# A change to a kernel

A Trainium2 kernel in raw Bass. Each change is traced through the code before it is run; then its result is given, and at the end why.

## The inputs

From the reference program:

~~~python
kernel_name = 'mk_prb_d1_jaxref_r4_38b7f1'
~~~

The reference program's inputs, by name, type and shape:

~~~text
L0_attn_x: float32 [2, 2048, 256]
L0_attn_time_decay: float32 [256]
L0_attn_time_first: float32 [256]
L0_attn_key_w: float32 [256, 256]
L0_attn_value_w: float32 [256, 256]
L0_attn_recep_w: float32 [256, 256]
L0_attn_out_w: float32 [256, 256]
L0_ffn_gate_w: float32 [8, 256]
L0_ffn_gate_b: float32 [8]
L0_ffn_w1: float32 [8, 256, 256]
L0_ffn_b1: float32 [8, 256]
L0_ffn_w3: float32 [8, 256, 256]
L0_ffn_b3: float32 [8, 256]
L0_ffn_w2: float32 [8, 256, 256]
L0_ffn_b2: float32 [8, 256]
L0_ffn_ws1: float32 [512, 256]
L0_ffn_bs1: float32 [512]
L0_ffn_ws3: float32 [512, 256]
L0_ffn_bs3: float32 [512]
L0_ffn_ws2: float32 [256, 512]
L0_ffn_bs2: float32 [256]
~~~

## The kernel

This version passes the check below. Parts that the changes do not touch are left out, as marked.

~~~python
from contextlib import ExitStack
import concourse.bass as bass
from concourse import mybir
F32 = mybir.dt.float32
F32R = mybir.dt.float32r
BF16 = mybir.dt.bfloat16
I32 = mybir.dt.int32
ALU = mybir.AluOpType
ACT = mybir.ActivationFunctionType
AX_X = mybir.AxisListType.X
ds = bass.ds
P = 128
B, T, C = 2, 2048, 256
TOK = B * T
E, TOPK = 8, 2
FF, SF = 256, 512
KC = C // P
KS = SF // P
TIMES = 256
STEP = B * TIMES
NSTEP = T // TIMES
Q = STEP // P
NT = TOK // P
HALF = TIMES // P
WALL = 2 * FF + C
# ... lines 26 to 31 stand in the diff
BATCH = 8
class At:
# ... lines 34 to 41 left out
    def uses(self, bufs):
        assert self.n % bufs == 0
        return self.u * (self.n // bufs) + self.r // bufs
    def buf(self, bufs):
        return self.r % bufs
def at_least(eng, sem, value):
    if isinstance(value, int) and value <= 0:
        return
    eng.wait_ge(sem, value)
class Own:
    def __init__(self, eng, sem):
        self.eng, self.sem, self.n = eng, sem, 0
    def mark(self, ins):
        ins.then_inc(self.sem, 1)
        self.n += 1
    def wait(self):
        self.eng.wait_ge(self.sem, self.n)
    def link(self, ins):
        self.mark(ins)
        self.wait()
class OwnIn:
    def __init__(self, eng, sem, at, per, done=0):
        self.eng, self.sem, self.base, self.per, self.n = eng, sem, at.i * per + done, per, 0
    def mark(self, ins):
        ins.then_inc(self.sem, 1)
        self.n += 1
    def wait(self):
        self.eng.wait_ge(self.sem, self.base + self.n)
    def link(self, ins):
        self.mark(ins)
# ... lines 72 to 78 stand in the diff
    nw_d = nc.dram_tensor("first_rows", (2 * E, 2 * FF), F32, kind="Internal").ap()
    y_d = nc.dram_tensor("expert_rows", (TILES * P, C), F32, kind="Internal").ap()
    with ExitStack() as kept:
        def sb(name, shape, dt, stack=kept, side=None):
            return stack.enter_context(nc.sbuf_tensor(name, shape, dt, side=side))
        ident = sb("ident", [P, P], F32)
        slots = sb("slots", [P, TOPK, NT], I32)
        gates = sb("gates", [P, TOPK, NT], F32)
        tile_tok = sb("tile_tok", [P, TILES], I32)
        tile_exp = sb("tile_exp", [P, TILES], I32)
        vec_tf = sb("vec_tf", [P, KC], F32)
        vec_td = sb("vec_td", [P, KC], F32)
        y_stored = [kept.enter_context(nc.semaphore(f"y_stored{b}")) for b in range(2)]
        coef_stored = kept.enter_context(nc.semaphore("coef_stored"))
        with ExitStack() as experts:
            y = [sb(f"y{b}", [P, 2, C], F32, experts, "right") for b in range(2)]
# ... lines 95 to 105 stand in the diff
            vr_hi, vr_lo = (sb(f"vr_{s}", [P, KC, 2 * C], F32R) for s in ("hi", "lo"))
            col0 = sb("col0", [P, KC, STEP], F32)
            col_hi0 = sb("col_hi0", [P, KC, STEP], F32R)
# ... lines 109 to 128 stand in the diff
                route_sync(sp)
                experts_sync(sp)
# ... lines 131 to 146 left out
            @block.vector
            def _(dve):
# ... lines 149 to 156 stand in the diff
        def bank(name, shape):
            return ctx.enter_context(nc.psum_tensor(name, shape, F32))
        def sem(name):
            return kept.enter_context(nc.semaphore(name))
        NX = 4
# ... lines 162 to 173 left out
        std = [sb(f"std{b}", [P, Q], F32) for b in range(2)]
        rstd = [sb(f"rstd{b}", [P, Q], F32) for b in range(2)]
        gw = sb("gw", [P, KC, E], F32)
        gb = sb("gb", [E, 1], F32)
        gated = [sb(f"gated{b}", [P, STEP], F32) for b in range(2)]
# ... lines 179 to 190 stand in the diff
        lane_i = sb("lane_i", [P, P], I32)
        lane = sb("lane", [P, P], F32)
        desc_i = sb("desc_i", [P, E], I32)
        desc = sb("desc", [P, E], F32)
        logits = sb("logits", [P, NT, E], F32)
        score = maps[0][:].rearrange("p (j e) -> p j e", e=E)
# ... lines 197 to 201 left out
        mask = sb("mask", [P, E, NT], BF16)
# ... lines 203 to 231 left out
        s_small = sem("s_small")
# ... lines 233 to 253 left out
        s_Lg = sem("s_Lg")
        s_LT = sem("s_LT")
# ... lines 256 to 266 stand in the diff
        s_mask = sem("s_mask")
        s_cnt = sem("s_cnt")
# ... lines 269 to 273 left out
        s_tok = sem("s_tok")
# ... lines 275 to 279 left out
        def sync(sp):
# ... lines 281 to 286 left out
            def load_w(i):
                at_least(sp, s_wlo, i - NW + 1)
                sp.dma_start(w_raw[i % NW], wv[ds(i, 1)].rearrange("o p n -> p (o n)")).then_inc(s_w[i % NW], 16)
            load_x(At(0, 0, NSTEP))
            sp.dma_start(gw[:], gate_w).then_inc(s_small, 16)
# ... lines 292 to 298 stand in the diff
                    sp.wait_ge(s_negz, 1)
                    sp.dma_start(w_neg[0:E, :], w_first).then_inc(s_negl, 16)
            for i in range(SOON):
                load_w(i)
            def step(a):
# ... lines 304 to 306 left out
                for b in range(B):
                    sp.dma_start(xnv[ds(a.i, 1), :, b, :, :].rearrange("o p h c -> p (o h) c"),
                                 xn[a.buf(2)][:, b * HALF:(b + 1) * HALF, 1:C + 1]
                                 ).then_inc(s_xout[a.buf(2)], 16)
# ... lines 311 to 319 left out
            for b in range(2):
                sp.wait_ge(s_xout[b], NSTEP // 2 * 32)
                load_w(SOON + NX + b)
            sp.wait_ge(s_L, NSTEP)
            for b in range(2):
                sp.wait_ge(s_Tout[b], NSTEP // 2 * 16)
# ... lines 326 to 338 stand in the diff
            own.n += 1
            nc.gpsimd.memset(w_neg[:], 0.0).then_inc(s_negz, 1)
            own.mark(nc.gpsimd.memset(ident[:], 0.0))
            own.wait()
            nc.gpsimd.affine_select(out=ident[:], in_=ident[:], compare_op=ALU.not_equal, fill=1.0,
                                    base=0, pattern=[[-1, P]], channel_multiplier=1).then_inc(s_const, 1)
            nc.gpsimd.affine_select(out=before_f[:], in_=ones_f[:], compare_op=ALU.is_gt, fill=0.0,
                                    base=0, pattern=[[1, P]], channel_multiplier=-1).then_inc(s_const, 1)
            nc.gpsimd.iota(lane_i[:], pattern=[[1, P]], base=0, channel_multiplier=0).then_inc(s_const, 1)
            nc.gpsimd.iota(base_i[:].rearrange("p (i b h) -> p i b h", b=B, h=HALF),
                           pattern=[[TIMES, NSTEP], [T, B], [P, HALF]], base=0,
                           channel_multiplier=0).then_inc(s_const, 1)
            nc.gpsimd.iota(row_i[:], pattern=[[0, 1]], base=0, channel_multiplier=1).then_inc(s_const, 1)
# ... lines 352 to 360 stand in the diff
            pool.dma_start(nw_d, w_neg[:]).then_inc(s_negd, 16)
            pool.wait_ge(s_negd, 16)
            pool.wait_ge(s_row1, 1)
            for i in range(E * KC):
# ... lines 365 to 367 left out
                pool.sem_inc(s_lgo, 1)
                pool.indirect_dma_start(
# ... lines 370 to 375 stand in the diff
                nc.scalar.activation(std[a.buf(2)][:], var[a.buf(2)][:], ACT.Sqrt).then_inc(s_std, 1)
            def logit(a):
                act.wait_ge(s_L, a.i + 1)
                at_least(act, s_LT, a.i - 1)
                nc.scalar.activation(gated[a.buf(2)][0:E, :], ps_G[a.buf(2)][:], ACT.Identity, bias=gb[:]
                                     ).then_inc(s_Lg, 1)
            def step(a, more=True, first=False):
# ... lines 383 to 385 left out
                at_least(act, s_Tout[a.buf(2)], a.uses(2) * 16)
                at_least(act, s_L, a.i - 1)
                nc.scalar.activation(xT[a.buf(2)][:, 0, :], ps_T[a.buf(2)][0][:], ACT.Copy)
                nc.scalar.activation(xT[a.buf(2)][:, 1, :], ps_T[a.buf(2)][1][:], ACT.Copy
# ... lines 390 to 401 stand in the diff
            step(At(0, 0, NSTEP), first=True)
            for i in range(1, NSTEP - 2):
# ... lines 404 to 407 left out
            def exps(n, first_step, last_step):
                t = slice(first_step * Q, last_step * Q)
                act.wait_ge(s_shift, n + 1)
                nc.scalar.activation(score[:, t], work[:, t], ACT.Exp).then_inc(s_exp, 1)
# ... lines 412 to 428 left out
        def tensor(pe):
            def turn(a):
# ... lines 431 to 436 left out
                mm.then_inc(s_T, 1)
            def gate(a):
                pe.wait_ge(s_xT, a.i + 1)
                at_least(pe, s_Lg, a.i - 1)
                for k in range(KC):
                    mm = nc.tensor.matmul(ps_G[a.buf(2)][:], gw[:, k, :], xT[a.buf(2)][:, k, :],
                                          start=(k == 0), stop=(k == KC - 1))
                mm.then_inc(s_L, 1)
            def back(a):
                pe.wait_ge(s_Lg, a.i + 1)
                at_least(pe, s_Lc, a.i - 1)
                for q in range(Q):
                    mm = nc.tensor.transpose(ps_L[a.buf(2)][:, q, :], gated[a.buf(2)][:, q * P:(q + 1) * P],
# ... lines 450 to 456 stand in the diff
                if 0 < i <= NSTEP:
# ... lines 458 to 460 left out
            pe.wait_ge(s_mask, 3)
# ... lines 462 to 465 left out
            for n in range(PAIRS // BATCH):
# ... lines 467 to 474 left out
                mm.then_inc(s_hotmm, 1)
        def vector(dve):
# ... lines 477 to 483 left out
            nc.vector.tensor_scalar(off127[:], row[:], float(P - 1), float(E), ALU.is_ge, ALU.mult
                                    ).then_inc(s_off, 1)
            dve.wait_ge(s_off, 1)
            nc.vector.tensor_scalar(row_of1[:], lane[:, 0:E], off127[:], None, ALU.add).then_inc(s_row1, 1)
# ... lines 488 to 495 stand in the diff
            nc.vector.memset(keep[:, :, 0:1], 0.0)
            PER = 2
            def measure(a):
                own = OwnIn(dve, s_stat, a, PER)
                dve.wait_ge(s_xin[a.buf(NX)], (a.uses(NX) + 1) * 32)
                for q in range(Q):
                    ins = nc.vector.bn_stats(stats[a.buf(2)][:, q, :], xin[a.buf(NX)][:, q, :])
                own.link(ins)
                dve.sem_inc(s_go, 1)
                for q in range(Q):
                    ins = nc.vector.bn_aggr(mv[a.buf(2)][:, q, :], stats[a.buf(2)][:, q, :])
# ... lines 507 to 511 left out
            def norm(a):
# ... lines 513 to 518 left out
                for q in range(Q):
                    ins = nc.vector.tensor_scalar(xn[a.buf(2)][:, q, 0:C], xin[a.buf(NX)][:, q, :],
                                                  mv[a.buf(2)][:, q, 0:1], rstd[a.buf(2)][:, q:q + 1],
                                                  ALU.subtract, ALU.mult)
                ins.then_inc(s_xn, 1)
# ... lines 524 to 533 stand in the diff
                nc.vector.tensor_tensor(lo, w_raw[i % NW], hi.bitcast(F32), ALU.subtract).then_inc(s_wlo, 1)
# ... lines 535 to 612 left out
            for n in range(PAIRS // BATCH):
# ... lines 614 to 632 left out
                nc.vector.tensor_tensor(hot_in[n % 2][:], part_b[:, 1, sl][:, None, :].broadcast_to([P, P, BATCH]),
                                        lane_b[:], ALU.is_equal).then_inc(s_hot, 1)
                dve.wait_ge(s_hott, n + 1)
                tj = n * BATCH % NT
                nc.vector.tensor_tensor(hot_tok[n % 2][:, 1], hot_tile[n % 2][:],
                                        base_b[:, tj:tj + BATCH][:, None, :].broadcast_to([P, TILES, BATCH]),
                                        ALU.mult).then_inc(s_hotd, 1)
# ... lines 640 to 642 left out
            own.link(nc.vector.tensor_copy(tok_f[:], ps_tok[:, 0, :]))
# ... lines 644 to 652 stand in the diff
        def bank(name, shape):
# ... lines 654 to 661 stand in the diff
        x_lo = [sb(f"x_lo{b}", [P, 2, KC, P], F32R) for b in range(2)]
        act1 = sb("act1", [P, 2, FF], F32)
        hid = sb("hid", [P, 2, FF], F32)
        h_hi = [sb(f"h_hi{b}", [P, 2, KC, P], F32R) for b in range(2)]
        h_lo = [sb(f"h_lo{b}", [P, 2, KC, P], F32R) for b in range(2)]
# ... lines 667 to 670 left out
        one = sb("one", [P, 1], F32)
        feed = sb("feed", [P, KC], F32)
        dif = raw_vr[:].rearrange("p k n -> p (k n)").rearrange("p (n k t) -> p n k t", n=2, k=KC)
        decay = sb("decay_t", [P, KC, PIECE], F32)
# ... lines 675 to 680 left out
        ps_y = [bank(f"ps_y{b}", [P, 2, C]) for b in range(2)]
# ... lines 682 to 691 left out
        c_hlo = sem("c_hlo")
# ... lines 693 to 698 stand in the diff
        c_wlo = sem("c_wlo")
# ... lines 700 to 715 left out
        def sync(sp):
# ... lines 717 to 721 left out
            def store_decay(v):
                sp.wait_ge(t_exp, v + 1)
                sp.dma_start(tab_d[v:v + 1, :, 0:1].rearrange("o p n k t -> p (o n k t)"),
                             decay[:].rearrange("p k t -> p (k t)")).then_inc(t_est, 16)
# ... lines 726 to 729 left out
            sp.wait_ge(s_tok, 1)
            for a in range(DUOS + 1):
# ... lines 732 to 736 left out
                if r == (2 if v == NPIECE else 3) and 0 < v <= NPIECE:
# ... lines 738 to 743 stand in the diff
                if a == 4 * LAST_V + 4:
                    assert (LAST_V - 1) % 2 == 0
                    sp.wait_ge(coef_stored, LAST_V * 16)
                    sp.dma_start(col0[:].rearrange("p k n -> p (k n)"), columns).then_inc(c_col, 16)
            sp.wait_ge(t_est, NPIECE * 16)
            sp.wait_ge(c_ld, len(loads) * 16)
        def gpsimd(pool):
# ... lines 751 to 759 left out
            def denominator(v):
# ... lines 761 to 766 left out
                own.link(nc.gpsimd.tensor_tensor(den[:], den[:], f[:, 1], ALU.add))
                own.close()
                nc.gpsimd.tensor_scalar(den[:], den[:], 1e-6, 2.0, ALU.add, ALU.mult).then_inc(t_den, 1)
            def factors(v):
                f = firsts[v % 2]
# ... lines 772 to 777 stand in the diff
                nc.gpsimd.tensor_tensor(lo[:], raw[:], hi[:].bitcast(F32), ALU.subtract).then_inc(c_wlo, 1)
            pool.wait_ge(s_tok, 1)
            for b in range(2):
                pool.wait_ge(s_xout[b], NSTEP // 2 * 32)
# ... lines 782 to 784 left out
            for a in range(DUOS):
# ... lines 786 to 791 stand in the diff
                    factors(v - 1)
                if r == 3 and v < NPIECE:
                    denominator(v)
            cut(1, col)
        def tensor(pe):
            def experts(a):
# ... lines 798 to 808 left out
            def three(out, hi, lo, e, cols, last):
                for k in range(KC):
                    for n, (x, w) in enumerate([(hi, w_hi), (hi, w_lo), (lo, w_hi)]):
                        mm = nc.tensor.matmul(out, x[:, k, :],
                                              w[:, ds(e, 1), k, cols].rearrange("p o n -> p (o n)"),
                                              start=(k == 0 and n == 0), stop=(last and k == KC - 1 and n == 2))
                return mm
            def up(a, es):
                pe.wait_ge(c_xlo, a + 1)
                at_least(pe, c_h, a - 1)
                for t in range(tiles(a)):
                    mm = three(ps_g[a % 2][:, t, :], x_hi[a % 2][:, t], x_lo[a % 2][:, t], es[t],
                               slice(0, 2 * FF), True)
                mm.then_inc(c_g, 1)
            def turn_h(a):
                pe.wait_ge(c_h, a + 1)
                at_least(pe, c_hlo, a)
                for t in range(tiles(a)):
                    for k in range(KC):
                        mm = nc.tensor.transpose(ps_h[:, t, k, :], hid[:, t, k * P:(k + 1) * P], ident[:])
# ... lines 829 to 845 stand in the diff
            up(0, es[0])
            turn_x(2)
            es[1] = experts(1)
            up(1, es[1])
# ... lines 850 to 860 left out
        def scalar(act):
# ... lines 862 to 886 left out
            def halves(v):
# ... lines 888 to 894 left out
                nc.scalar.activation(decay[:], dif[:, 1], ACT.Relu).then_inc(t_sides, 1)
            def exps(v):
                f = firsts[v % 2]
                act.wait_ge(t_sides, v + 1)
                nc.scalar.activation(decay[:], decay[:], ACT.Exp, scale=-1.0).then_inc(t_exp, 1)
                if v == 0:
                    act.wait_ge(t_feed, 2)
                for c in range(KC):
# ... lines 903 to 908 stand in the diff
            silu(0)
            cut_x(2)
            for a in range(DUOS):
# ... lines 912 to 917 left out
                if a > 0:
# ... lines 919 to 924 stand in the diff
                if a == DUOS - 2:
                    act.wait_ge(c_col, 16)
                    nc.scalar.activation(col[1][:], col0[:], ACT.Copy).then_inc(c_whi, 1)
            result(DUOS - 1)
        def vector(dve):
            def cut_x(a):
# ... lines 931 to 935 left out
                nc.vector.tensor_tensor(x_lo[a % 2][:, 0:n], ps_x[:, 0:n], x_hi[a % 2][:, 0:n].bitcast(F32),
                                        ALU.subtract).then_inc(c_xlo, 1)
# ... lines 938 to 972 left out
            def scan_b(v):
# ... lines 974 to 978 left out
                for c in range(KC):
                    ins = nc.vector.tensor_tensor_scan(out=s_b[:, c, 1:PIECE + 1], data0=decay[:, c, :],
                                                       data1=one[:].broadcast_to([P, PIECE]), initial=s_b[:, c, 0:1],
                                                       op0=ALU.mult, op1=ALU.add)
                ins.then_inc(t_bb, 1)
            def invert(v, i):
                c, h = divmod(i, 2)
                part = den[:, c, h * (PIECE // 2):(h + 1) * (PIECE // 2)]
                dve.wait_ge(t_den, v + 1)
# ... lines 988 to 994 stand in the diff
            nc.vector.memset(s_p[:, :, 0:1], -10000.0)
            nc.vector.tensor_scalar(grow[:], vec_td[:], 0.0, None, ALU.max).then_inc(t_own, 1)
            dve.wait_ge(t_own, 1)
            nc.vector.tensor_scalar(feed[:], vec_td[:], -10000.0, None, ALU.add).then_inc(t_feed, 1)
            dve.wait_ge(t_feed, 1)
            nc.vector.tensor_scalar(feed[:], feed[:], 10000.0, 0.0, ALU.add, ALU.min).then_inc(t_feed, 1)
# ... lines 1001 to 1007 left out
            for a in range(DUOS):
# ... lines 1009 to 1022 left out
                if r == 2:
                    if v < NPIECE:
                        scan_b(v)
                    if 0 < v < NPIECE:
# ... lines 1027 to 1035 stand in the diff
        def bank(name, shape):
            return ctx.enter_context(nc.psum_tensor(name, shape, F32))
        def sem(name):
            return kept.enter_context(nc.semaphore(name))
# ... lines 1040 to 1043 left out
        xT = [col0, sb("col1", [P, KC, STEP], F32)]
        x_hi = [col_hi0, sb("col_hi1", [P, KC, STEP], F32R)]
        x_lo = [col_lo0, sb("col_lo1", [P, KC, STEP], F32R)]
        res = [sb(f"res{b}", [P, Q, C], F32) for b in range(2)]
# ... lines 1048 to 1053 stand in the diff
        th = sb("th", [P, KC, B, TIMES], F32)
        rw = sb("rw", [P, KC, B, TIMES], F32)
# ... lines 1056 to 1063 left out
        ps_w = [bank(f"ps_w{b}", [P, STEP]) for b in range(4)]
        b_xT = [sem(f"b_xT{b}") for b in range(2)]
        b_res = [sem(f"b_res{b}") for b in range(2)]
# ... lines 1067 to 1070 left out
        b_go = sem("b_go")
        b_whi = sem("b_whi")
# ... lines 1073 to 1079 stand in the diff
        b_rw = sem("b_rw")
        b_ahi = sem("b_ahi")
# ... lines 1082 to 1087 left out
        b_slo = sem("b_slo")
        b_o = sem("b_o")
# ... lines 1090 to 1096 stand in the diff
        LAST = At(NSTEP // 2 - 1, 1, 2)
        def steps(eng, body):
# ... lines 1099 to 1145 left out
        def gpsimd(pool):
            def gather(a):
                at_least(pool, b_slot, a.i * TOPK - TOPK)
                nc.gpsimd.tensor_copy(picked[a.buf(2)][:], slots[:, :, ds(a.i * Q, Q)]).then_inc(b_idx, 1)
                pool.wait_ge(b_idx, a.i + 1)
                pool.sem_inc(b_go, 1)
                for k in range(TOPK):
                    for q in range(Q):
                        pool.indirect_dma_start(
                            out=yg[a.buf(2)][:, k, q, :], out_offset=None, in_=y_d[:, :],
                            in_offset=bass.IndirectOffsetOnAxis(ap=picked[a.buf(2)][:, k, q:q + 1], axis=0)
                        ).then_inc(b_gath[a.buf(2)], 16)
            def cut(a):
                pool.wait_ge(b_xhi, a.i)
# ... lines 1160 to 1177 stand in the diff
                nc.tensor.matmul(out, w_hi, x_hi, start=start, stop=False)
                nc.tensor.matmul(out, w_hi, x_lo, start=False, stop=False)
                return nc.tensor.matmul(out, w_lo, x_hi, start=False, stop=stop)
            def columns(out, hi, lo, n0, xh, xl):
                for k in range(KC):
                    mm = three(out, hi[:, k, n0:n0 + P], lo[:, k, n0:n0 + P], xh[:, k, :], xl[:, k, :],
                               k == 0, k == KC - 1)
                return mm
            def values(a):
# ... lines 1187 to 1192 left out
                for m in range(KC):
                    mm = columns(ps_r[:, m, :], vr_hi, vr_lo, C + m * P, x_hi[a.buf(2)], x_lo[a.buf(2)])
                mm.then_inc(b_r, 1)
            def shared(a):
                for m in range(KS):
# ... lines 1198 to 1201 left out
                    columns(ps_w[m % 2 * 2][:], s13_hi, s13_lo, m * P, x_hi[a.buf(2)], x_lo[a.buf(2)])
                    columns(ps_w[m % 2 * 2 + 1][:], s13_hi, s13_lo, SF + m * P, x_hi[a.buf(2)],
# ... lines 1204 to 1215 stand in the diff
                    pe.wait_ge(b_h, a.i * KS + KS - 1)
                    for q in range(early):
# ... lines 1218 to 1223 left out
                for q in range(Q):
                    if q < early:
                        mm = hidden(q, KS - 1)
# ... lines 1227 to 1235 left out
            def step(a, first, left):
                values(a)
                if first:
                    pe.wait_ge(e_yc, DUOS)
                    pe.wait_ge(b_wlo, 1)
                else:
                    outputs(a.plus(-1))
                shared(a)
# ... lines 1244 to 1249 stand in the diff
            def cut_x(a):
                act.wait_ge(b_xT[a.buf(2)], (a.uses(2) + a.buf(2)) * 16)
                at_least(act, b_z, a.i * KS - KS)
                nc.scalar.activation(x_hi[a.buf(2)][:], xT[a.buf(2)][:], ACT.Copy).then_inc(b_xhi, 1)
# ... lines 1254 to 1294 left out
        def vector(dve):
# ... lines 1296 to 1322 left out
            def receive(a):
                dve.wait_ge(b_tanh, a.i + 1)
                at_least(dve, b_ahi, a.i)
                nc.vector.scalar_tensor_tensor(
                    out=rw[:].rearrange("p k b t -> p (k b t)"), in0=th[:].rearrange("p k b t -> p (k b t)"),
                    scalar=1.0, in1=part_a[:].rearrange("p k b t -> p (k b t)"), op0=ALU.add, op1=ALU.mult
                ).then_inc(b_rw, 1)
# ... lines 1330 to 1336 stand in the diff
                for q in (g % 2 * 2, g % 2 * 2 + 1):
                    ins = nc.vector.scalar_tensor_tensor(
                        out=res[buf][:, q, :], in0=yg[buf][:, k, q, :],
                        scalar=gates[:, k, ds(a.i * Q + q, 1)], in1=res[buf][:, q, :],
                        op0=ALU.mult, op1=ALU.add)
                if g % 2:
                    ins.then_inc(b_slot, 1)
            def add_outputs(a, q0=0, q1=Q):
                dve.wait_ge(b_slot, a.i * TOPK + TOPK)
                for q in range(q0, q1):
                    dve.wait_ge(b_o, a.i * Q + q + 1)
# ... lines 1348 to 1403 left out
def kernel(**inputs):
# ... lines 1405 to 1407 left out
    def get(name):
        return np.asarray(inputs[name])
# ... lines 1410 to 1415 left out
    bias = np.concatenate([get("L0_ffn_b1"), get("L0_ffn_b3")], axis=1)
    arrays = {
        "x": get("L0_attn_x"),
        "decay": by_partition(get("L0_attn_time_decay")),
        "first": by_partition(get("L0_attn_time_first")),
        "wvr": np.concatenate([cols("L0_attn_value_w"), cols("L0_attn_recep_w")], axis=1),
        "wo": cols("L0_attn_out_w"),
        "gate_w": by_partition(cols("L0_ffn_gate_w")),
# ... lines 1424 to 1435 stand in the diff
    args = [nc.dram_tensor(k, v.shape, mybir.dt.from_np(v.dtype), kind="ExternalInput").ap()
            for k, v in arrays.items()]
    out = nc.dram_tensor("out", _OUT, F32, kind="ExternalOutput").ap()
    build(nc, *args, out)
    r = run(nc, [arrays], core_ids=[0])
    return r.results[0]["out"]
~~~

## The check

Each version is built for the chip and then run in the instruction-level simulator with its race detector on. The run must end, and the outputs must be finite and agree with the reference within bounds. A version can fail by a data race, a semaphore race, a deadlock, NaN or inf, wrong values, a read of memory that it has not written, or a refusal by the build. The simulator fills memory that was never written with NaN and refuses most reads of bytes that still belong to an earlier tile. The race detector takes semaphore waits and drains, with what follows from them, as order. Queue order serves between TensorE's matmuls and transposes, except in the row-tile case below; on another engine it does not order a compute instruction's write after an earlier compute instruction's read, whatever the distance. It also counts as data races, when nothing orders them, two engines on one PSUM bank and 32-partition quadrant, reads included; two matmuls from different row tiles of one tiling mode into one bank and quadrant; and two Pool instructions in which different Q7 cores both read or both write the same 16 partitions, the cores being counted from each operand's start partition. A wait on an engine's compute instruction covers its earlier compute instructions. Most reads of SBUF or PSUM bytes last written under another tensor's name are refused, padding included.

## Change 1, to the kernel above

~~~diff
--- before.py
+++ after.py
@@ -26,6 +26,7 @@
 TILES = TOK * TOPK // P + E - 1
 DUOS = -(-TILES // 2)
 EPS = 1e-5
+TERMS = 32
 PIECE = 256
 NPIECE = T // PIECE
 PAIRS = TOPK * NT
@@ -72,7 +73,7 @@
         self.wait()
     def close(self):
         assert self.n == self.per, (self.n, self.per)
-def build(nc, x, decay, first, wvr, wo, gate_w, gate_b, w_all, w_first, b_all, ws13, bs1, bs3, ws2, bs2, out):
+def build(nc, x, decay, first, wvr, wo, gate_w, gate_b, w_all, w_first, b_all, ws13, bs1, bs3, ws2, out):
     xn_d = nc.dram_tensor("xn_rows", (TOK, C), F32, kind="Internal").ap()
     xT_d = nc.dram_tensor("xn_columns", (P, NSTEP, KC * STEP), F32, kind="Internal").ap()
     tab_d = nc.dram_tensor("mix_tables", (T // PIECE, P, 3, KC, PIECE), F32, kind="Internal").ap()
@@ -95,11 +96,10 @@
             firsts1 = sb("firsts1", [P, 2, KC, PIECE], F32, experts, "right")
             w_hi = sb("w_hi", [P, E, KC, WALL], F32R, experts, "right")
             w_lo = sb("w_lo", [P, E, KC, WALL], F32R, experts, "right")
-            bias_hl = sb("bias_hl", [P, E, C], F32R, experts, "right")
-            ones2 = sb("ones2", [P, P], F32R, experts, "right")
+            terms = sb("terms", [P, NT, TERMS], F32, experts, "right")
             route_sync, route_gpsimd, route_tensor, route_scalar, route_vector, placed = route(
-                nc, kept, x, first, decay, vec_tf, vec_td, gate_w, gate_b, w_all, w_first, nw_d, b_all, xn_d, xT_d, ident, slots, gates,
-                  tile_tok, tile_exp, w_hi, w_lo, bias_hl, ones2)
+                nc, kept, x, first, decay, vec_tf, vec_td, gate_w, gate_b, w_all, w_first, nw_d, xn_d, xT_d, ident, slots, gates,
+                  tile_tok, tile_exp, w_hi, w_lo, terms)
             raw_s13 = sb("raw_s13", [P, KC, 2 * SF], F32)
             raw_s2 = sb("raw_s2", [P, KS, C], F32)
             raw_o = sb("raw_o", [P, KC, C], F32)
@@ -109,20 +109,22 @@
             col_lo0 = sb("col_lo0", [P, KC, STEP], F32R)
             vec_b1 = sb("vec_b1", [P, KS], F32)
             vec_b3 = sb("vec_b3", [P, KS], F32)
-            row_b2 = sb("row_b2", [P, C], F32)
+            rows = sb("rows", [P, Q, C], F32)
+            gT = sb("gT", [P, NSTEP, P], F32R)
+            rows_b = sb("rows_b", [P, Q, C], F32R)
             raw_vr = sb("raw_vr", [P, KC, 2 * C], F32, experts, "right")
+            rows_hi = sb("rows_hi", [P, Q, C], F32R, experts, "right")
             experts_sync, experts_gpsimd, experts_tensor, experts_scalar, experts_vector, over = run_experts(
                 nc, kept, placed, xn_d, y_d, y, y_stored, firsts1, coef_stored, tab_d, vec_tf, vec_td, ident, tile_tok, tile_exp, w_hi, w_lo,
-                        bias_hl, ones2, (raw_vr, vr_hi, vr_lo), (col0, col_hi0, col_lo0),
+                        terms, (rows, rows_hi, gT, rows_b), (raw_vr, vr_hi, vr_lo), (col0, col_hi0, col_lo0),
                         [(vec_b1[:], bs1), (vec_b3[:], bs3),
                          (raw_s13[:], ws13.rearrange("(k p) n -> p k n", p=P)),
                          (raw_o[:], wo.rearrange("(k p) n -> p k n", p=P)),
-                         (raw_s2[:], ws2.rearrange("(k p) n -> p k n", p=P)),
-                         (row_b2[:], bs2.rearrange("(a n) -> a n", a=1).broadcast_to([P, C]))],
+                         (raw_s2[:], ws2.rearrange("(k p) n -> p k n", p=P))], b_all,
                         wvr.rearrange("(k p) n -> p k n", p=P), xT_d[:, 0, :])
         mix_sync, mix_gpsimd, mix_tensor, mix_scalar, mix_vector = mix(
             nc, kept, over, x, xT_d, y_d, y_stored, coef_stored, tab_d, out, slots, gates, vr_hi, vr_lo, raw_s13, raw_o, raw_s2,
-            col0, col_hi0, col_lo0, vec_b1, vec_b3, row_b2)
+            col0, col_hi0, col_lo0, vec_b1, vec_b3, gT, rows_b)
         with nc.Block() as block:
             @block.sync
             def _(sp):
@@ -149,8 +151,8 @@
                 route_vector(dve)
                 experts_vector(dve)
                 mix_vector(dve)
-def route(nc, kept, x, first, decay, vec_tf, vec_td, gate_w, gate_b, w_all, w_first, nw_d, b_all, xn_d, xT_d, ident, slots, gates,
-          tile_tok, tile_exp, w_hi, w_lo, bias_hl, ones2):
+def route(nc, kept, x, first, decay, vec_tf, vec_td, gate_w, gate_b, w_all, w_first, nw_d, xn_d, xT_d, ident, slots, gates,
+          tile_tok, tile_exp, w_hi, w_lo, terms):
     with ExitStack() as ctx:
         def sb(name, shape, dt):
             return ctx.enter_context(nc.sbuf_tensor(name, shape, dt))
@@ -179,12 +181,9 @@
         w_neg = sb("w_neg", [2 * E, 2 * FF], F32)
         off127 = sb("off127", [P, 1], F32)
         row_of1 = sb("row_of1", [P, E], I32)
-        BR = E * C // P
-        b_raw = sb("b_raw", [P, BR], F32)
-        b_hi = sb("b_hi", [P, BR], F32R)
-        b_lo = sb("b_lo", [P, BR], F32R)
         ones_f = sb("ones_f", [P, P], F32)
-        pick2 = sb("pick2", [P, P], F32)
+        dense = sb("dense", [P, NT, E], F32)
+        dense_hi = sb("dense_hi", [P, NT, E], F32R)
         before_f = sb("before_f", [P, P], F32)
         ones = sb("ones", [P, P], BF16)
         before = sb("before", [P, P], BF16)
@@ -256,11 +255,7 @@
         s_Lc = sem("s_Lc")
         s_xout = [sem(f"s_xout{b}") for b in range(2)]
         s_Tout = [sem(f"s_Tout{b}") for b in range(2)]
-        s_bzero = sem("s_bzero")
-        s_bhi = sem("s_bhi")
-        s_blo = sem("s_blo")
-        s_bias = sem("s_bias")
-        s_two = sem("s_two")
+        s_terms = sem("s_terms")
         s_dve = sem("s_dve")
         s_shift = sem("s_shift")
         s_exp = sem("s_exp")
@@ -292,7 +287,6 @@
             sp.dma_start(gb[:], gate_b.rearrange("(n a) -> n a", a=1)).then_inc(s_small, 16)
             sp.dma_start(vec_tf[:], first).then_inc(s_small, 16)
             sp.dma_start(vec_td[:], decay).then_inc(s_small, 16)
-            sp.dma_start(b_raw[:], b_all.rearrange("(p r) -> p r", p=P)).then_inc(s_small, 16)
             for i in range(1, NX):
                 load_x(At(0, i, NSTEP))
                 if i == 1:
@@ -326,13 +320,6 @@
                 load_w(SOON + NX + 2 + b)
             for i in range(NW, E * KC):
                 load_w(i)
-            sp.wait_ge(s_bhi, 1)
-            sp.wait_ge(s_blo, 1)
-            sp.wait_ge(s_bzero, NSTEP)
-            bias = bias_hl[:].rearrange("h e n -> h (e n)").bitcast(F32)
-            sp.dma_start(bias[0:1, :].rearrange("o (p r) -> o p r", p=P), b_hi[:].bitcast(F32)).then_inc(s_bias, 16)
-            sp.dma_start(bias[1:2, :].rearrange("o (p r) -> o p r", p=P), b_lo[:].bitcast(F32)).then_inc(s_bias, 16)
-            sp.wait_ge(s_bias, 32)
         def gpsimd(pool):
             own = Own(pool, s_pool)
             nc.gpsimd.memset(ones_f[:], 1.0).then_inc(s_pool, 1)
@@ -352,9 +339,9 @@
             nc.gpsimd.iota(desc_i[:], pattern=[[-1, E]], base=E, channel_multiplier=0).then_inc(s_const, 1)
             for b in range(2):
                 nc.gpsimd.memset(gated[b][:], 0.0).then_inc(s_const, 1)
-            nc.gpsimd.memset(pick2[:], 0.0).then_inc(s_two, 1)
-            pool.wait_ge(s_two, 1)
-            nc.gpsimd.memset(pick2[0:2, :], 1.0).then_inc(s_two, 1)
+            nc.gpsimd.memset(terms[:], 0.0).then_inc(s_terms, 1)
+            pool.wait_ge(s_terms, 1)
+            nc.gpsimd.memset(terms[:, :, 3 * E:3 * E + 2], 1.0).then_inc(s_terms, 1)
             pool.wait_ge(s_negl, 16)
             nc.gpsimd.tensor_scalar(w_neg[:], w_neg[:], -1.0, None, ALU.mult).then_inc(s_neg, 1)
             pool.wait_ge(s_neg, 1)
@@ -370,6 +357,16 @@
                     out=w_raw[i % NW][:, 0:2 * FF], out_offset=None, in_=nw_d,
                     in_offset=bass.IndirectOffsetOnAxis(ap=index, axis=0), compute_op=ALU.add
                 ).then_inc(s_less[i % NW], 16)
+            pool.wait_ge(s_mask, 3)
+            nc.gpsimd.tensor_tensor(dense[:], score, mask[:].rearrange("p e j -> p j e"), ALU.mult
+                                    ).then_inc(s_terms, 1)
+            pool.wait_ge(s_terms, 3)
+            nc.gpsimd.tensor_copy(dense_hi[:], dense[:]).then_inc(s_terms, 1)
+            pool.wait_ge(s_terms, 4)
+            nc.gpsimd.tensor_tensor(terms[:, :, E:2 * E], dense[:], dense_hi[:].bitcast(F32), ALU.subtract)
+            for n in (0, 2):
+                ins = nc.gpsimd.tensor_copy(terms[:, :, n * E:(n + 1) * E], dense_hi[:].bitcast(F32))
+            ins.then_inc(s_terms, 1)
         def scalar(act):
             def root(a):
                 act.wait_ge(s_var, a.i + 1)
@@ -390,12 +387,10 @@
                                      ).then_inc(s_xT, 1)
                 if not first:
                     logit(a.plus(-1))
-                nc.scalar.activation(bias_hl[:, a.i, :].bitcast(F32), ident[:, 0:1].broadcast_to([P, C]),
-                                     ACT.Copy, scale=0.0).then_inc(s_bzero, 1)
             def split(i):
                 act.wait_ge(s_less[i % NW], (i // NW + 1) * 16)
                 nc.scalar.activation(w_parts[0][:, i, :], w_raw[i % NW], ACT.Copy).then_inc(s_whi, 1)
-            act.wait_ge(s_small, 80)
+            act.wait_ge(s_small, 64)
             act.wait_ge(s_const, 8)
             assert E == NSTEP
             root(At(0, 0, NSTEP))
@@ -450,7 +445,7 @@
                                              ident[:])
                 mm.then_inc(s_LT, 1)
             pe.wait_ge(s_const, 6)
-            pe.wait_ge(s_small, 80)
+            pe.wait_ge(s_small, 64)
             for i in range(NSTEP + 2):
                 if i < NSTEP:
                     turn(At(0, i, NSTEP))
@@ -488,8 +483,6 @@
             nc.vector.tensor_copy(ones[:], ones_f[:])
             for b in range(2):
                 nc.vector.memset(xn[b][:, :, C:C + 1], 1.0)
-            dve.wait_ge(s_two, 2)
-            nc.vector.tensor_copy(ones2[:], pick2[:])
             nc.vector.memset(keep[:], 1.0)
             nc.vector.tensor_copy(before[:], before_f[:]).then_inc(s_mask, 1)
             dve.wait_ge(s_mask, 1)
@@ -524,10 +517,6 @@
             def take(a):
                 dve.wait_ge(s_LT, a.i + 1)
                 nc.vector.tensor_copy(logits[:, ds(a.i * Q, Q), :], ps_L[a.buf(2)][:, :, 0:E]).then_inc(s_Lc, 1)
-            dve.wait_ge(s_small, 80)
-            nc.vector.tensor_copy(b_hi[:], b_raw[:]).then_inc(s_bhi, 1)
-            dve.wait_ge(s_bhi, 1)
-            nc.vector.tensor_tensor(b_lo[:], b_raw[:], b_hi[:].bitcast(F32), ALU.subtract).then_inc(s_blo, 1)
             def split(i):
                 dve.wait_ge(s_whi, i + 1)
                 hi, lo = (w[:, i, :] for w in w_parts)
@@ -644,9 +633,9 @@
             own.link(nc.vector.tensor_tensor(tok_f[:], ps_tok[:, 1, :], tok_f[:], ALU.add))
             nc.vector.tensor_scalar(tile_tok[:], tok_f[:], 0.0, float(TOK - 1), ALU.max, ALU.min
                                     ).then_inc(s_tok, 1)
-        return sync, gpsimd, tensor, scalar, vector, (s_tok, s_xout, s_bias)
+        return sync, gpsimd, tensor, scalar, vector, (s_tok, s_xout, s_terms)
 def run_experts(nc, kept, placed, xn_d, y_d, y, y_stored, firsts1, coef_stored, tab_d, vec_tf, vec_td, ident, tile_tok, tile_exp,
-                w_hi, w_lo, bias_hl, ones2, vr, col, loads, wvr, columns):
+                w_hi, w_lo, terms, bias, vr, col, loads, b_all, wvr, columns):
     with ExitStack() as ctx:
         def sb(name, shape, dt):
             return ctx.enter_context(nc.sbuf_tensor(name, shape, dt))
@@ -654,8 +643,11 @@
             return ctx.enter_context(nc.psum_tensor(name, shape, F32))
         def sem(name):
             return kept.enter_context(nc.semaphore(name))
-        s_tok, s_xout, s_bias = placed
+        s_tok, s_xout, s_terms = placed
         raw_vr, col0 = vr[0], col[0]
+        rows, rows_hi, gT, rows_b = bias
+        row32 = sb("row32", [P, 1], I32)
+        is_lo = sb("is_lo", [P, 3], F32)
         NG = 4
         xg = [sb(f"xg{b}", [P, 2, C], F32) for b in range(NG)]
         x_hi = [sb(f"x_hi{b}", [P, 2, KC, P], F32R) for b in range(2)]
@@ -693,6 +685,16 @@
         c_y = sem("c_y")
         c_yc = sem("c_yc")
         c_ld = sem("c_ld")
+        c_turn = sem("c_turn")
+        c_gT = sem("c_gT")
+        c_zero = sem("c_zero")
+        c_rows = sem("c_rows")
+        c_rhi = sem("c_rhi")
+        c_iota = sem("c_iota")
+        c_mask = sem("c_mask")
+        c_own = sem("c_own")
+        c_rowsb = sem("c_rowsb")
+        A_ZERO, A_ROWS, A_HI, A_LO = 6, 8, 14, 16
         c_vr = sem("c_vr")
         c_col = sem("c_col")
         c_whi = sem("c_whi")
@@ -738,6 +740,10 @@
                     store_coef(v - 1)
                 if 0 < a <= len(loads):
                     sp.dma_start(*loads[a - 1]).then_inc(c_ld, 16)
+                if a == A_ROWS:
+                    sp.wait_ge(c_zero, 1)
+                    for q in range(Q):
+                        sp.dma_start(rows[TERMS * q:TERMS * q + 3 * E + 2, q, :], b_all).then_inc(c_rows, 16)
                 if a == 4 * LAST_V + 1:
                     sp.wait_ge(t_sides, NPIECE)
                     sp.dma_start(raw_vr[:], wvr).then_inc(c_vr, 16)
@@ -772,6 +778,14 @@
                 pool.wait_ge(t_rec, v + 1)
                 nc.gpsimd.tensor_tensor(f, f, den[:, None].broadcast_to([P, 2, KC, PIECE]),
                                         ALU.mult).then_inc(t_coef, 1)
+            def low_rows():
+                pool.wait_ge(c_rhi, 1)
+                pool.wait_ge(c_mask, 4)
+                nc.gpsimd.tensor_scalar(rows[:], rows[:], is_lo[:, 1:2], None, ALU.mult)
+                nc.gpsimd.tensor_scalar(rows_hi[:], rows_hi[:].bitcast(F32), is_lo[:, 2:3], None, ALU.mult
+                                        ).then_inc(c_own, 1)
+                pool.wait_ge(c_own, 1)
+                nc.gpsimd.tensor_tensor(rows_b[:], rows[:], rows_hi[:].bitcast(F32), ALU.add).then_inc(c_rowsb, 1)
             def cut(n, parts):
                 raw, hi, lo = parts
                 pool.wait_ge(c_whi, n + 1)
@@ -786,6 +800,11 @@
                 v, r = divmod(a, 4)
                 if a + AHEAD < DUOS:
                     gather(a + AHEAD)
+                if a == A_ZERO:
+                    nc.gpsimd.memset(rows[:], 0.0).then_inc(c_zero, 1)
+                    nc.gpsimd.iota(row32[:], pattern=[[0, 1]], base=0, channel_multiplier=1).then_inc(c_iota, 1)
+                if a == A_LO:
+                    low_rows()
                 if r == 1 and v == NPIECE:
                     cut(0, vr)
                 if r == (1 if v == NPIECE else 2) and 0 < v <= NPIECE:
@@ -829,17 +848,21 @@
                 mm.then_inc(c_th, 1)
             def down(a, es):
                 pe.wait_ge(c_hlo, a + 1)
+                if a < 2:
+                    pe.wait_ge(c_gT, a + 1)
                 at_least(pe, c_yc, a - 1)
                 for t in range(tiles(a)):
-                    three(ps_y[a % 2][:, t, :], h_hi[a % 2][:, t], h_lo[a % 2][:, t], es[t],
-                          slice(2 * FF, WALL), False)
-                    mm = nc.tensor.matmul(ps_y[a % 2][:, t, :], ones2[:],
-                                          bias_hl[:, ds(es[t], 1), :].rearrange("p o n -> p (o n)"),
-                                          start=False, stop=True)
+                    mm = three(ps_y[a % 2][:, t, :], h_hi[a % 2][:, t], h_lo[a % 2][:, t], es[t],
+                               slice(2 * FF, WALL), True)
                 mm.then_inc(c_y, 1)
             es = {}
             pe.wait_ge(s_tok, 1)
-            pe.wait_ge(s_bias, 32)
+            pe.wait_ge(s_terms, 5)
+            for i in range(NSTEP):
+                mm = nc.tensor.transpose(ps_y[i // 4][:].rearrange("p t c -> p (t c)")[:, i % 4 * P:(i % 4 + 1) * P],
+                                         terms[:, i * Q:(i + 1) * Q, :].rearrange("p q n -> p (q n)"), ident[:])
+                if i % 4 == 3:
+                    mm.then_inc(c_turn, 1)
             turn_x(0)
             turn_x(1)
             es[0] = experts(0)
@@ -903,6 +926,10 @@
                     nc.scalar.activation(f[:, 0, c, :], f[:, 0, c, :], ACT.Exp, scale=-1.0, bias=feed[:, c:c + 1])
                 nc.scalar.activation(f[:, 1], f[:, 1], ACT.Exp, scale=-1.0).then_inc(t_exp_f, 1)
             act.wait_ge(s_tok, 1)
+            for h in range(2):
+                act.wait_ge(c_turn, h + 1)
+                nc.scalar.activation(gT[:, 4 * h:4 * h + 4, :].rearrange("p j n -> p (j n)"),
+                                     ps_y[h][:].rearrange("p t c -> p (t c)"), ACT.Copy).then_inc(c_gT, 1)
             halves(0)
             cut_x(0)
             cut_x(1)
@@ -919,6 +946,10 @@
                     result(a - 1)
                 if r == 0 and 0 < v < NPIECE:
                     halves(v)
+                if a == A_HI:
+                    act.wait_ge(c_rows, 16 * Q)
+                    act.wait_ge(c_zero, 1)
+                    nc.scalar.activation(rows_hi[:], rows[:], ACT.Copy).then_inc(c_rhi, 1)
                 if a == DUOS - 4:
                     act.wait_ge(c_vr, 16)
                     nc.scalar.activation(vr[1][:], raw_vr[:], ACT.Copy).then_inc(c_whi, 1)
@@ -988,7 +1019,16 @@
                 ins = nc.vector.reciprocal(part, part)
                 if i == 2 * KC - 1:
                     ins.then_inc(t_rec, 1)
+            def low_mask():
+                own = Own(dve, c_mask)
+                dve.wait_ge(c_iota, 1)
+                own.link(nc.vector.tensor_scalar(row32[:], row32[:], TERMS - 1, None, ALU.bitwise_and))
+                nc.vector.tensor_scalar(is_lo[:, 0:1], row32[:], float(3 * E + 1), None, ALU.is_equal)
+                own.link(nc.vector.tensor_scalar(is_lo[:, 1:2], row32[:], float(2 * E), None, ALU.is_ge))
+                own.link(nc.vector.tensor_tensor(is_lo[:, 1:2], is_lo[:, 1:2], is_lo[:, 0:1], ALU.subtract))
+                own.mark(nc.vector.tensor_scalar(is_lo[:, 2:3], is_lo[:, 1:2], -2.0, 1.0, ALU.mult, ALU.add))
             dve.wait_ge(s_tok, 1)
+            dve.wait_ge(s_terms, 5)
             nc.vector.memset(zero[:], 0.0)
             nc.vector.memset(one[:], 1.0)
             nc.vector.memset(s_b[:, :, 0:1], 0.0).then_inc(t_carry, 1)
@@ -1027,9 +1067,11 @@
                         invert(v - 1, 3)
                 if r == 3 and v < LAST_V:
                     differences(v + 1)
-        return sync, gpsimd, tensor, scalar, vector, (c_y, c_yc, c_wlo)
+                if a == A_ZERO + 2:
+                    low_mask()
+        return sync, gpsimd, tensor, scalar, vector, (c_y, c_yc, c_wlo, c_gT, c_rowsb)
 def mix(nc, kept, over, x, xT_d, y_d, y_stored, coef_stored, tab_d, out, slots, gates, vr_hi, vr_lo, raw_s13, raw_o, raw_s2,
-        col0, col_hi0, col_lo0, vec_b1, vec_b3, row_b2):
+        col0, col_hi0, col_lo0, vec_b1, vec_b3, gT, rows_b):
     with ExitStack() as ctx:
         def sb(name, shape, dt):
             return ctx.enter_context(nc.sbuf_tensor(name, shape, dt))
@@ -1048,6 +1090,7 @@
         yg = [sb(f"yg{b}", [P, TOPK, Q, C], F32) for b in range(2)]
         picked = [sb(f"rows{b}", [P, TOPK, Q], I32) for b in range(2)]
         sa = sb("sa", [P, KC * B, TIMES + 1], F32)
+        g_now = [sb(f"g_now{b}", [P, P], F32R) for b in range(2)]
         table = [sb(f"table{b}", [P, 3, KC, TIMES], F32) for b in range(2)]
         part_a = sb("part_a", [P, KC, B, TIMES], F32)
         part_v = sb("part_v", [P, KC, B, TIMES], F32)
@@ -1073,7 +1116,7 @@
         b_wlo = sem("b_wlo")
         b_xhi = sem("b_xhi")
         b_xlo = sem("b_xlo")
-        b_xb = sem("b_xb")
+        b_gc = sem("b_gc")
         b_v = sem("b_v")
         b_r = sem("b_r")
         b_tanh = sem("b_tanh")
@@ -1090,7 +1133,7 @@
         b_fin = sem("b_fin")
         b_a = sem("b_a")
         b_slot = sem("b_slot")
-        e_y, e_yc, e_wlo = over
+        e_y, e_yc, e_wlo, e_gT, e_rows = over
         xv = x.rearrange("b (i h p) c -> i p b h c", h=HALF, p=P)
         ov = out.rearrange("b (i h p) c -> i p b h c", h=HALF, p=P)
         MIX = 5
@@ -1160,18 +1203,19 @@
                 at_least(pool, b_z, a.i * KS - KS)
                 nc.gpsimd.tensor_tensor(x_lo[a.buf(2)][:], xT[a.buf(2)][:], x_hi[a.buf(2)][:].bitcast(F32),
                                         ALU.subtract).then_inc(b_xlo, 1)
-            def bias(a):
-                pool.wait_ge(b_res[a.buf(2)], (a.uses(2) + 1) * 32)
-                nc.gpsimd.tensor_tensor(res[a.buf(2)][:], res[a.buf(2)][:],
-                                        row_b2[:, None, :].broadcast_to([P, Q, C]), ALU.add).then_inc(b_xb, 1)
+            def pick(a):
+                at_least(pool, b_o, a.i * Q - Q)
+                nc.gpsimd.tensor_copy(g_now[a.buf(2)][:], gT[:, ds(a.i, 1), :].rearrange("p o n -> p (o n)")
+                                      ).then_inc(b_gc, 1)
             def step(a, first, left):
-                bias(a)
+                pick(a)
                 if left > 0:
                     cut(a.plus(1))
                     gather(a.plus(1))
             for b in range(2):
                 pool.wait_ge(y_stored[b], (DUOS + 1 - b) // 2 * 16)
             gather(At(0, 0, 2))
+            pool.wait_ge(e_gT, 2)
             steps(pool, step)
         def tensor(pe):
             def three(out, w_hi, w_lo, x_hi, x_lo, start, stop):
@@ -1204,12 +1248,15 @@
                             x_lo[a.buf(2)]).then_inc(b_z, 1)
             def outputs(a, last=False):
                 def mixed(q):
+                    nc.tensor.matmul(ps_w[q][:, 0:C], g_now[a.buf(2)][:], rows_b[:, q, :],
+                                     start=True, stop=False)
                     for k in range(KC):
                         three_rows(ps_w[q][:, 0:C], a_hi, a_lo, k, slice(q * P, (q + 1) * P), o_hi, o_lo,
-                                   k == 0, False)
+                                   False, False)
                 def hidden(q, m):
                     return three_rows(ps_w[q][:, 0:C], s_hi, s_lo, m, slice(q * P, (q + 1) * P), s2_hi, s2_lo,
                                       False, m == KS - 1)
+                pe.wait_ge(b_gc, a.i + 1)
                 pe.wait_ge(b_alo, a.i + 1)
                 early = 2 if last else 0
                 if last:
@@ -1244,6 +1291,7 @@
                 if first:
                     pe.wait_ge(b_wlo, 3)
             pe.wait_ge(e_wlo, 2)
+            pe.wait_ge(e_rows, 1)
             steps(pe, step)
             outputs(LAST, last=True)
         def scalar(act):
@@ -1330,7 +1378,7 @@
             def experts(a, g):
                 buf, k = a.buf(2), g // 2
                 if g == 0:
-                    dve.wait_ge(b_xb, a.i + 1)
+                    dve.wait_ge(b_res[buf], (a.uses(2) + 1) * 32)
                     dve.wait_ge(b_gath[buf], (a.uses(2) + 1) * 16 * TOPK * Q)
                 if g == 2:
                     dve.wait_ge(b_slot, a.i * TOPK + 1)
@@ -1424,12 +1472,11 @@
         "gate_b": get("L0_ffn_gate_b"),
         "w_all": np.concatenate([np.concatenate([up[:, 1:], bias[:, None]], axis=1), cols("L0_ffn_w2")], axis=2),
         "w_first": up[:, 0],
-        "b_all": get("L0_ffn_b2").reshape(-1),
+        "b_all": np.concatenate([get("L0_ffn_b2")] * 3 + [get("L0_ffn_bs2")[None]] * 2, axis=0),
         "ws13": np.concatenate([cols("L0_ffn_ws1"), cols("L0_ffn_ws3")], axis=1),
         "bs1": by_partition(get("L0_ffn_bs1")),
         "bs3": by_partition(get("L0_ffn_bs3")),
         "ws2": cols("L0_ffn_ws2"),
-        "bs2": get("L0_ffn_bs2"),
     }
     arrays = {k: np.ascontiguousarray(v) for k, v in arrays.items()}
     nc = bacc.Bacc("TRN2", target_bir_lowering=False, num_devices=1)
~~~

### Trace

1. Hunks in order.
- Constants and `build`: `TERMS = 32`; `bs2` dropped. `bias_hl`, `ones2` and `row_b2` go; `terms`, `rows`, `gT`, `rows_b` and `rows_hi` come.
- Route: `b_raw`, `b_hi`, `b_lo` and `pick2` go; `dense` and `dense_hi` come. `s_bzero`, `s_bhi`, `s_blo`, `s_bias` and `s_two` go; `s_terms` comes. `s_small` 80 becomes 64. Pool fills `terms`.
- Experts: `row32`, `is_lo` and nine semaphores. PE transposes `terms` into `ps_y`, ACT copies it to `gT`, `rows` is loaded and cut, and `down` loses its bias matmul.
- Mix: `g_now`, `pick` and `b_gc`; one leading matmul in `mixed`; `b_xb` becomes `b_res`.
- Host: `b_all` is 26 by 256.

2. `s_small`: the remaining DMAs are gw, gb, `vec_tf` and `vec_td`, so 4 x 16 = 64. DVE loses its own wait, but ACT's wait reaches it through `s_Lg` and `s_LT` before any read of `vec_td`.

3. `s_terms`: memset gives 1, ones in columns 24:26 give 2, `dense` 3, `dense_hi` 4, the last copy 5. The reads of `dense` follow `pool.wait_ge(s_terms, 3)` and those of `dense_hi` follow the wait for 4. Columns 8:16, 0:8 and 16:24 are disjoint. Whether `score` is final at `s_mask` 3, and untouched later, lies in lines left out.

4. The algebra. Transposing `terms[:, i*Q:(i+1)*Q, :]` gives partition 32q+n, column token. `rows[32q:32q+26, q, :]` holds three copies of b2 and two of bs2; the rest is zero. `is_lo` is (n >= 16) minus (n == 25), so rows 16 to 24 are low parts and row 25 is high. `rows*is_lo + rows_hi*(1-2*is_lo)` gives raw minus hi on low rows and hi elsewhere. Products are g_hi b_hi, g_lo b_hi, g_hi b_lo, plus both halves of bs2. Values are right if `score` times `mask` equals the gates.

5. Semaphores of the mask: links give 1, 2, 3 and the last mark 4; `pool.wait_ge(c_mask, 4)` matches. The `is_lo[:, 0:1]` write precedes the link to 2 and is covered by it. `c_rows` gets 4 x 16 = 64 = `16 * Q`. SP waits `c_zero` before loading, ACT waits `c_rows`, and Pool's in-place write waits `c_rhi`. Order closes.

6. PSUM: `ps_y[0]` takes i = 0..3 and `ps_y[1]` takes 4..7, 4 x 128 fp32 = 2 KiB each. ACT reads half h after `c_turn` h+1. `down(0)` and `down(1)` wait `c_gT` 1 and 2 before overwriting. PE on bank 1 during ACT's read of bank 0 is no collision, which the Trainium skill's PSUM page states for different banks.

7. Mix: `pick(a)` waits for `b_o` at (a-1)*4, which is the end of outputs(a-2), the last user of that `g_now` buffer. PE issues outputs(a-2) in step a-1, so there is no cycle. `start=True` moved to the first matmul, and the k loop no longer starts. `e_gT` 2 and `e_rows` 1 cover the sources. DVE's `b_res` wait uses the count that Pool used.

8. Space. Left through `rows_b`: 1664 + 47168 = 48832 B, assuming 32 B padding. Right: y 4096, firsts1 4096, `w_hi` and `w_lo` 98304, `terms`, `raw_vr` and `rows_hi` 12288, in all 118784 B. Known expert tensors add more than 30 KiB. Some declarations are left out, so no total is formed; room looks tight but is not shown exceeded.

9. Reuse of route's bytes. Who in experts writes them while Pool still reads? Route's last Pool work is `tensor_tensor(terms[...], dense[:], dense_hi...)` and two copies of `dense_hi`, incrementing `s_terms` to 5. Added `s_terms, 5` waits stand on PE and on DVE. ACT's write of `gT` follows `c_turn`, so it inherits PE's wait.

10. Pool itself: `experts_gpsimd` begins with `pool.wait_ge(s_tok, 1)` and the `s_xout` waits. `s_tok` comes from DVE and `s_xout` from SP's stores; neither chain waits for `s_terms`, as its name is new and the left-out lines are unchanged. The loop then calls `gather(a + AHEAD)`, a DMA into `xg`. With NG = 4, the first four gathers have no previous user to wait for. Nothing printed puts the reads of `dense` and `dense_hi` before those writes.

11. Do bytes overlap? `xg` starts after `row32` and `is_lo`, at 48832 + 64 = 48896, and runs to 57088. In route, `dense` follows at least the 1664 B base, `xin` 4 x 4096, `xn` 2 x 4112, `xT` 2 x 4096, small statistics of about 0.5 KiB, `gated` 4096, `w_neg` 2048 and `ones_f` 512: about 41.7 thousand B, plus fresh weight buffers of 3072 B each, apparently SOON of them. By these sizes alone, for SOON = 2 `dense_hi` is near 48896; for 3 `dense` is near 50944; for 4 near 54016. Each of these estimates falls inside `xg`. The value of SOON and the exact list are in lines left out, so the overlap is likely, not proved.

12. Does Pool's queue order a DMA write after its earlier compute reads? The check says queue order on an engine other than TensorE does not order a compute instruction's write after an earlier compute instruction's read. The Trainium skill's GPSIMD page says completion gates only what waits on the instruction's semaphore. In time the gather comes much later, behind `s_tok`, so values would be right; the detector would still see no order.

13. SP's loads at a >= 1 overwrite route bytes too; lines 732 to 736 probably hold the `c_yc` wait but are left out. The memset of `rows` at a = 6 sits behind left-out gather waits.

14. Weighing: arithmetic, counts, banks and the mix hand-over close. The open place is Pool's unfenced last reads of `dense` and `dense_hi` against the first gathers into `xg`; the space sum and `score` reuse are lesser risks. The forecast is a data race there, with moderate confidence because the placement is partly hidden.

Verdict before the run: it fails with a data race (chance of passing: 46 in 100).

### Result

The version passed the check. It also gave the right result on a Trainium2 chip.

## Why change 1 passed

A near version was refused by the build:

~~~text
AssertionError: tensor_scalar on nc.gpsimd: op0=bitwise_and and op1=bypass must each be one of bypass, add, subtract, mult, max, min, is_equal, is_gt, is_ge, is_le, is_lt, the Pool engine's TENSOR_SCALAR op set (neuron-cc: NCC_IXCG966 "Instruction engine check failed (Pool)"; a bit-vector op pair is a Vector-engine-only form there, NCC_IBIR766). not_equal and the bit-vector ops run on nc.vector.tensor_scalar; divide, pow, mod and abs_max on neither engine's tensor_scalar
  line 134, in build: @block.gpsimd
  line 137, in _: experts_gpsimd(pool)
  line 816, in gpsimd: low_mask()
[cut]
~~~

From that version to this one (the hunks that bear on the fault; 7 others are left out):

~~~diff
--- before.py
+++ after.py
@@ -691,4 +691,5 @@
         c_rows = sem("c_rows")
         c_rhi = sem("c_rhi")
+        c_iota = sem("c_iota")
         c_mask = sem("c_mask")
         c_own = sem("c_own")
@@ -780,22 +781,10 @@
             def low_rows():
                 pool.wait_ge(c_rhi, 1)
+                pool.wait_ge(c_mask, 4)
                 nc.gpsimd.tensor_scalar(rows[:], rows[:], is_lo[:, 1:2], None, ALU.mult)
                 nc.gpsimd.tensor_scalar(rows_hi[:], rows_hi[:].bitcast(F32), is_lo[:, 2:3], None, ALU.mult
                                         ).then_inc(c_own, 1)
-                pool.wait_ge(c_own, 4)
+                pool.wait_ge(c_own, 1)
                 nc.gpsimd.tensor_tensor(rows_b[:], rows[:], rows_hi[:].bitcast(F32), ALU.add).then_inc(c_rowsb, 1)
-            def low_mask():
-                nc.gpsimd.iota(row32[:], pattern=[[0, 1]], base=0, channel_multiplier=1).then_inc(c_own, 1)
-                pool.wait_ge(c_own, 1)
-                nc.gpsimd.tensor_scalar(row32[:], row32[:], TERMS - 1, None, ALU.bitwise_and).then_inc(c_own, 1)
-                pool.wait_ge(c_own, 2)
-                nc.gpsimd.tensor_scalar(is_lo[:, 0:1], row32[:], float(3 * E + 1), None, ALU.is_equal)
-                nc.gpsimd.tensor_scalar(is_lo[:, 1:2], row32[:], float(2 * E), None, ALU.is_ge).then_inc(c_own, 1)
-                pool.wait_ge(c_own, 3)
-                nc.gpsimd.tensor_tensor(is_lo[:, 1:2], is_lo[:, 1:2], is_lo[:, 0:1], ALU.subtract).then_inc(c_mask, 1)
-                pool.wait_ge(c_mask, 1)
-                nc.gpsimd.tensor_scalar(is_lo[:, 2:3], is_lo[:, 1:2], -2.0, 1.0, ALU.mult, ALU.add
-                                        ).then_inc(c_mask, 1)
-                pool.wait_ge(c_mask, 2)
             def cut(n, parts):
                 raw, hi, lo = parts
@@ -814,5 +803,5 @@
                 if a == A_ZERO:
                     nc.gpsimd.memset(rows[:], 0.0).then_inc(c_zero, 1)
-                    low_mask()
+                    nc.gpsimd.iota(row32[:], pattern=[[0, 1]], base=0, channel_multiplier=1).then_inc(c_iota, 1)
                 if a == A_LO:
                     low_rows()
@@ -1031,5 +1020,14 @@
                 if i == 2 * KC - 1:
                     ins.then_inc(t_rec, 1)
+            def low_mask():
+                own = Own(dve, c_mask)
+                dve.wait_ge(c_iota, 1)
+                own.link(nc.vector.tensor_scalar(row32[:], row32[:], TERMS - 1, None, ALU.bitwise_and))
+                nc.vector.tensor_scalar(is_lo[:, 0:1], row32[:], float(3 * E + 1), None, ALU.is_equal)
+                own.link(nc.vector.tensor_scalar(is_lo[:, 1:2], row32[:], float(2 * E), None, ALU.is_ge))
+                own.link(nc.vector.tensor_tensor(is_lo[:, 1:2], is_lo[:, 1:2], is_lo[:, 0:1], ALU.subtract))
+                own.mark(nc.vector.tensor_scalar(is_lo[:, 2:3], is_lo[:, 1:2], -2.0, 1.0, ALU.mult, ALU.add))
             dve.wait_ge(s_tok, 1)
+            dve.wait_ge(s_terms, 5)
             nc.vector.memset(zero[:], 0.0)
             nc.vector.memset(one[:], 1.0)
@@ -1070,4 +1068,6 @@
                 if r == 3 and v < LAST_V:
                     differences(v + 1)
+                if a == A_ZERO + 2:
+                    low_mask()
         return sync, gpsimd, tensor, scalar, vector, (c_y, c_yc, c_wlo, c_gT, c_rowsb)
 def mix(nc, kept, over, x, xT_d, y_d, y_stored, coef_stored, tab_d, out, slots, gates, vr_hi, vr_lo, raw_s13, raw_o, raw_s2,
~~~

The easiest place to break was the low-row mask. `tensor_scalar(row32[:], row32[:], TERMS - 1, None, ALU.bitwise_and)` is legal only on the right engine. The near version issued it as `nc.gpsimd.tensor_scalar`, and the build refused it. The message gives the rule: bit-vector ops are outside Pool's TENSOR_SCALAR set and run on `nc.vector.tensor_scalar`. The Trainium skill's page on DVE scalar operands and raw-bit mode agrees that the Vector engine's AND is exact.

Here Pool keeps only the `iota` with `c_iota`, and `low_mask` moves to `nc.vector`. The hand-over holds. `dve.wait_ge(c_iota, 1)` follows the iota at a = 6, and DVE runs the mask at a = 8. Three links and one mark bring `c_mask` to 4. `pool.wait_ge(c_mask, 4)` stands before `low_rows` reads `is_lo` at a = 16. In `low_rows`, `pool.wait_ge(c_own, 1)` orders both in-place products before the sum.

The `s_terms`, `c_gT`, `b_gc` and `b_o` waits carry `terms`, `gT` and `g_now`; the `c_zero`, `c_rows`, `c_rhi` and `e_rows` waits carry `rows`, `rows_hi` and `rows_b`. What keeps the first gathers clear of `dense` and `dense_hi` is not printed; the detector reported no race there.

The trace in hindsight. The forecast drawn from steps 10 to 12 went wrong. Step 10's "Nothing printed puts the reads of `dense` and `dense_hi` before those writes" may be true of the print, but a race between these reads and writes also needs shared bytes. Step 11 built those from "apparently SOON of them" and from a tensor list with unseen declarations, then called overlap "likely". Its printed sizes recount correctly, yet they fix no address. The run shows that the pair either does not overlap or is ordered; the print does not say which. Step 14 turned that open question into a forecast.

Step 5 counted `c_mask` correctly but never asked whether `ALU.bitwise_and` on an I32 tile is allowed on its engine. The printed `nc.vector.tensor_scalar` and the skill's raw-bit rule would have closed it. Steps 3, 4, 6 and 7 hold. The passing version shows neither of the lesser risks of step 14, space and `score` reuse.

To carry over. When a change adds a bitwise op to a small mask computation, check that it is issued on the Vector engine and that counted semaphores carry its input from Pool and its result back. A DMA write into SBUF and an unordered compute read there become a race forecast only once the shared bytes are established.
